# A change to a kernel

A Trainium2 kernel in raw Bass. Each change is traced through the code before it is run; then its result is given, and at the end why.

## The inputs

From the reference program:

~~~python
kernel_name = 'mk_audio_tower_d1_tok_audfeat768_r4_b19ad9'
~~~

The reference program's inputs, by name, type and shape:

~~~text
x: float32 [32, 125, 192]
L0_tok_w: float32 [192, 1]
L0_tok_b: float32 [1]
L0_attn_w_qkv: float32 [576, 192]
L0_attn_b_qkv: float32 [576]
L0_attn_w_proj: float32 [192, 192]
L0_attn_b_proj: float32 [192]
L0_attn_sw_qkv: float32 [576]
L0_attn_sw_proj: float32 [192]
L0_attn_s_a1: float32 [1]
L0_attn_s_attn: float32 [1]
L0_attn_s_a2: float32 [1]
L0_attn_s_a3: float32 [1]
L0_ffn_scale: float32 [192]
L0_ffn_gate_w: float32 [16, 192]
L0_ffn_gate_b: float32 [16]
L0_ffn_w1: float32 [16, 192, 384]
L0_ffn_b1: float32 [16, 384]
L0_ffn_w2: float32 [16, 192, 192]
L0_ffn_b2: float32 [16, 192]
~~~

## The kernel

This version passes the check below. Parts that the changes do not touch are left out, as marked.

~~~python
from contextlib import ExitStack
import numpy as np
import concourse.bass as bass
from concourse import mybir
ALU = mybir.AluOpType
ACT = mybir.ActivationFunctionType
AX = mybir.AxisListType.X
F32 = mybir.dt.float32
F16 = mybir.dt.float16
BF16 = mybir.dt.bfloat16
I8 = mybir.dt.int8
I16 = mybir.dt.int16
I32 = mybir.dt.int32
U16 = mybir.dt.uint16
B, N, C = 32, 125, 192
KEEP = 88
H, DH = 12, 16
E, FF = 16, 192
T = B * KEEP
TT = T // 128
NQ = B // 4
NT = 3 * NQ
MAIN = 96
# ... lines 24 to 33 stand in the diff
RATIO_M = float(np.float32((4.0 / 3.0) * (1.0 - 2.0 ** -9) * (1.0 + 2.0 ** -20))) * 2.0 ** 112
def audio_tower(nc, x, tok_w, tok_b, w_qkv, b_qkv, w_proj, b_proj, sw_qkv, sw_proj, s_a1, s_attn,
                s_a2, s_a3, ffn_scale, gate_w, gate_b, w1, b1, w2, b2, out):
    ctx = ExitStack()
    with ctx:
# ... lines 39 to 42 left out
        def sem(name):
            return ctx.enter_context(nc.semaphore(name))
        out_rows = out.rearrange("b n c -> (b n) c")
        base_dram = nc.dram_tensor("base_rows", (T, C), F32, kind="Internal").ap()
        arena = sb("arena", [128, B * C], F32)
        used = [0]
        def carve(shape, dt, size):
            count = int(np.prod(shape)) * size
            words = (count + 3) // 4
            view = arena[:, used[0]:used[0] + words].bitcast(dt) if dt != F32 else arena[:, used[0]:used[0] + words]
            used[0] += words
            if len(shape) == 2:
                return view.rearrange("p (a b) -> p a b", a=shape[0])
            if len(shape) == 3:
                return view.rearrange("p (a b c) -> p a b c", a=shape[0], b=shape[1])
            return view
# ... lines 59 to 70 left out
        w1s = sb("w1s", [128, 4, E, 2 * FF], F16)
        w2s = sb("w2s", [128, 4, E, C], F16)
        tT = sb("tT", [128, 3, T], F16)
        tE = sb("tE", [128, T], F16)
        fwT = sb("fwT", [MAIN, T], F16)
# ... lines 76 to 100 left out
        idh = sb("idh", [128, 128], F16)
# ... lines 102 to 127 left out
        b2s = sb("b2s", [MAIN, C], F16)
        stage_in = [stage, tT[:, :, :].rearrange("p a b -> p (a b)").bitcast(F32)[:, 0:3072].rearrange("p (e x) -> p e x", e=2)]
        w_nat = tE[0:MAIN, :].bitcast(F32)[:, 0:6 * C].rearrange("p (j c) -> p j c", j=6)
        wp_nat = fwT[:, :].bitcast(F32)[:, 0:2 * C].rearrange("p (j c) -> p j c", j=2)
        w_i8 = fwT[:, :].bitcast(I8)[:, 1536:1536 + 6 * C].rearrange("p (j c) -> p j c", j=6)
        wp_i8 = fwT[:, :].bitcast(I8)[:, 2688:2688 + 2 * C].rearrange("p (j c) -> p j c", j=2)
        w_wide = pTs[0:MAIN, :, :].rearrange("p a b -> p (a b)").bitcast(F16).rearrange("p (j c) -> p j c", j=6)
        wp_wide = S_w[0:MAIN, :, :].rearrange("p a b -> p (a b)").bitcast(BF16)[:, 0:768].rearrange("p (j h d) -> p j h d", j=2, h=H)
        junk = [buf[0:N, :, :].rearrange("p a b -> p (a b)")[:, C * i:C * i + C] for buf in (S_sq, S_e) for i in range(5)]
        diag = [buf[0:N, :, :].rearrange("p a b -> p (a b)").bitcast(F32)[:, 0:4 * N].rearrange("p (b n) -> p b n", b=4)
                for buf in (S_g, S_rho, S_rb, S_ratio)]
# ... lines 139 to 152 stand in the diff
        tw = pTs[:, :, :].rearrange("p a b -> p (a b)")[:, 0:3 * 2 * C].bitcast(F16).rearrange("p (i c) -> p i c", i=3)
        used[0] = 0
        based = [carve([3, C], F32, 4) for _ in range(2)]
        flat = stage[:, :, :].rearrange("p a b -> p (a b)")
        offs = [0]
        def cut(width):
            offs[0] += TT * width
            return flat[:, offs[0] - TT * width:offs[0]].rearrange("p (t w) -> p t w", t=TT)
        gates, marked = cut(E + 8), cut(E + 8)
        best, keep4 = cut(8), cut(8)
        fw, fw2, fwq = cut(E), cut(E), cut(E)
# ... lines 164 to 167 left out
        pS = pb("pS", [128, 4, 512], F32)
        pP = pb("pP", [128, 2, 1024], BF16)
        pO = pb("pO", [128, 512], F32)
        pX = pb("pX", [128, 512], F32)
# ... lines 172 to 174 left out
        xsel_ps = [pS[:, 2 * i:2 * i + 2, :].rearrange("p b (t c) -> p (b t) c", t=2)[:, 0:3, 0:C] for i in range(2)]
        bc_ps = [pO[:, 0:4 * N].rearrange("p (b n) -> p b n", b=4), pX[:, 0:4 * N].rearrange("p (b n) -> p b n", b=4)]
        wT_ps = [pP[:, i, :].bitcast(F16) for i in range(2)]
        wpT_ps = pS[:, 3, :].bitcast(BF16)[:, 0:HC * C].rearrange("p (c n) -> p c n", c=HC)
        xT_ps = pX[:, 0:C].bitcast(F16).rearrange("p (k n) -> p k n", k=3)
        v_ps = pX[0:MAIN, 0:2 * C].rearrange("p (b c) -> p b c", b=2)
        first_ps = [pX] + [pS[:, j, :] for j in range(4)] + [pO]
        v_first = [bank[0:MAIN, 0:2 * C].rearrange("p (b c) -> p b c", b=2) for bank in (pX, pS[:, 0, :])]
# ... lines 183 to 191 stand in the diff
            norm1 high1 low1 pool_steps xT_tail xr_filled xr_drained qk_cast v_8 v_cast
            scores_ready u_ready max_ready w_ready g_ready rho_ready pow_ready sq_ready e_ready
            sum_ready sum1_ready ln_ready y_ready ratio_ready rb_ready p_ready pT_ready pTs_ready o_ready
            o8_ready oq_ready proj_ready pr_a pr_b resid stats2
            dve_chain root2 var2 ssq2 base_ready base_saved norm2 scaled2 high2 low2 tT_filled tT_drained te_copied coeffs
# ... lines 197 to 209 stand in the diff
            return kf[:, col:col + 1]
        def low_halves(eng, pairs, full, done):
            eng.tensor_tensor(pairs[:, :, C:256], full[:, :, CA:C], pairs[:, :, CA:C], ALU.subtract).then_inc(done, 1)
            eng.tensor_tensor(pairs[:, :, 256:384], full[:, :, 0:CA], pairs[:, :, 0:CA], ALU.subtract).then_inc(done, 1)
        def tile_slots(eng, slot):
            for st in range(3):
                slot(st, st, st // 3)
            with eng.Fori(0, 2) as i:
                for st in range(3, 9):
# ... lines 219 to 232 stand in the diff
            def small(dst, src):
                sp.dma_start(dst, src, allow_slow_non_contiguous=True).then_inc(s["small_loaded"], 16)
            sp.dma_start(wtok[:, :], tok_w.rearrange("c o -> o c").partition_broadcast(N) if False else
                         tok_w.rearrange("c o -> (o c)").partition_broadcast(N)).then_inc(s["tok_loaded"], 16)
            for g in range(4):
                sp.dma_start(x_in[:, 8 * g:8 * g + 8, :],
# ... lines 239 to 241 left out
            sp.dma_start(w_nat, w_qkv.rearrange("(j p) c -> p j c", p=MAIN)).then_inc(s["nat_loaded"], 16)
            sp.dma_start(wp_nat, w_proj.rearrange("(j p) c -> p j c", p=MAIN)).then_inc(s["nat_loaded"], 16)
# ... lines 244 to 250 left out
            sp.wait_ge(s["pads_zeroed"], 2)
# ... lines 252 to 255 left out
            sp.wait_ge(s["extra_zero"], 1)
            gT = gate_w.rearrange("e c -> c e")
            for dst, src in ((extra[:, 0:E], gT[0:CA]), (extra[0:CB, E:2 * E], gT[CA:C]),
# ... lines 259 to 263 left out
                sp.dma_start(dst, src, allow_slow_non_contiguous=True).then_inc(s["extra_loaded"], 16)
            def load_pair(r, e):
                st, two = stage_in[r], bass.ds(e, 2)
                loads = [(st[:, :, 0:384], w1[two, 0:CA, :]), (st[:, :, 768:960], w2[two, 0:CA, :])]
                for p in (0, 64):
                    loads += [(st[p:p + CB, :, 384:768], w1[two, CA:C, :]), (st[p:p + CB, :, 960:1152], w2[two, CA:C, :])]
                for dst, src in loads:
                    sp.dma_start(dst, src.rearrange("e k f -> k e f")).then_inc(stage_loaded[r], 16)
                for p in (64, 96):
                    sp.dma_start(st[p:p + 1, :, 1152:1536], b1[two, :].unsqueeze(0)).then_inc(stage_loaded[r], 16)
            sp.wait_ge(s["zeroed"], 7)
            for r in range(2):
# ... lines 276 to 282 stand in the diff
                sp.wait_ge(s["base_ready"], 3 * (q + 1))
                row = 4 * KEEP * q
                sp.dma_start(base_dram[row:row + 3 * KEEP].rearrange("(i p) c -> p i c", p=KEEP),
                             based[r][0:KEEP, :, :]).then_inc(base_saved[r], 16)
                row += 3 * KEEP
                sp.dma_start(base_dram[row:row + 64].rearrange("(i p) c -> p i c", p=TAIL),
                             based[r][MAIN:128, 0:2, :]).then_inc(base_saved[r], 16)
                sp.dma_start(base_dram[row + 64:row + KEEP],
# ... lines 291 to 312 stand in the diff
            pool.memset(qkB[:, :], 0.0).then_inc(s["pads_zeroed"], 1)
            pool.memset(extra[:, :], 0.0).then_inc(s["extra_zero"], 1)
            for t in (idf, idh, idb):
# ... lines 316 to 326 left out
            for t in (WA, WD, stage[:, :, 1152:1536], stage_in[1][:, :, 1152:1536], vq[0], vq[1], wp_wide):
                pool.memset(t[tuple([slice(None)] * len(t.shape))], 0.0).then_inc(s["zeroed"], 1)
            def low_extra():
                pool.wait_ge(s["extra_high"], 4)
                for done, (dst, a, b) in enumerate(((gws[:, 1, :], extra[:, 0:E], gws[:, 0, :]),
                                                    (gws[0:CB, 3, :], extra[0:CB, E:2 * E], gws[0:CB, 2, :]),
                                                    (gws[96:128, 3, :], extra[96:128, 2 * E:3 * E], gws[96:128, 3, :]),
# ... lines 334 to 349 stand in the diff
                for j in range(4):
                    b = 4 * g + j
                    pool.wait_ge(s["ranked"], b + 1)
# ... lines 353 to 373 left out
            def settled():
                pool.sem_inc(s["pool_steps"], 1)
# ... lines 376 to 391 left out
            def slot(st, n, q):
                i, rn = st % 3, (st // 3 + 1) % 2
                if 2 <= st <= NT + 1:
                    pool.wait_ge(s["o8_ready"], n - 1)
                    if st >= 3:
                        pool.wait_ge(s["proj_ready"], n - 2)
                    settled()
                    pool.tensor_copy(oq[:, :], o8[:, :]).then_inc(s["oq_ready"], 1)
                if st == 22:
                    pool.wait_ge(s["nat8"], 8)
                    pool.wait_ge(s["oq_ready"], n - 1)
                    pool.memset(tE[64:128, :], 0.0).then_inc(s["te_ones"], 1)
                    for m, p in enumerate((64, 96)):
                        pool.wait_ge(s["te_ones"], m + 1)
# ... lines 406 to 413 stand in the diff
                    if i == 2:
                        cast_v(q + 1, rn, 0)
                        cast_v(q + 1, rn, 1)
                if i == 2 and st // 3 + 2 < NQ:
                    low_x(q + 2)
            tile_slots(pool, slot)
            for q in range(NQ):
                pool.wait_ge(s["scaled2"], q + 1)
                pool.wait_ge(s["high2"], q + 1)
                low_halves(pool, tw, ts_, s["low2"])
            pool.wait_ge(s["te_ones"], 3)
# ... lines 425 to 430 stand in the diff
            act.wait_ge(s["nat8"], 8)
            act.activation(w_wide[:, :, 0:C], w_i8, ACT.Copy).then_inc(s["nat_wide"], 1)
            act.activation(w_wide[:, :, C:256], w_i8[:, :, CA:C], ACT.Copy).then_inc(s["nat_wide"], 1)
            for j in range(2):
                act.activation(wp_wide[:, j, :, 0:DH], wp_i8[:, j, :].rearrange("p (h d) -> p h d", d=DH),
                               ACT.Copy).then_inc(s["nat_wide"], 1)
            act.wait_ge(s["wt_ps"], 3)
            for dst, src in ((WA, wT_ps[0]), (WD, wT_ps[1])):
                act.activation(dst[:, 0:768].rearrange("p (g d) -> p g d", d=32)[:, :, 0:DH],
                               src[:, 0:2 * C].rearrange("p (g d) -> p g d", d=DH), ACT.Copy).then_inc(s["wt_done"], 1)
                act.activation(dst[:, 768:768 + C], src[:, 2 * C:3 * C], ACT.Copy).then_inc(s["wt_done"], 1)
            act.activation(WpT[:, :, :], wpT_ps, ACT.Copy).then_inc(s["wt_done"], 1)
            def high_extra():
                act.wait_ge(s["extra_scaled"], 1)
                for dst, src in ((gws[:, 0, :], extra[:, 0:E]), (gws[:, 2, :], extra[:, E:2 * E]),
                                 (gws[64:128, 3, :], extra[64:128, 2 * E:3 * E]), (b2s[:, :], extra[0:MAIN, 3 * E:])):
# ... lines 447 to 462 stand in the diff
                if q == 0:
                    high_extra()
                if q == 1:
                    st = stage_in[0]
                    act.wait_ge(s["consts"], 1)
                    act.wait_ge(stage_loaded[0], 128)
                    act.activation(st[64:128, :, 1152:1344], st[64:128, :, 1152:1344], ACT.Copy, scale=WS)
                    act.activation(st[64:128, :, 1344:1536], st[64:128, :, 1344:1536], ACT.Identity, scale=WS,
                                   bias=one_ws[64:128, :]).then_inc(s["bias_scaled"], 1)
                    act.activation(st[:, :, 0:1152], st[:, :, 0:1152], ACT.Copy, scale=WS).then_inc(s["stage_scaled"], 1)
# ... lines 473 to 477 left out
            def high_x(q):
                act.wait_ge(s["norm1"], 3 * q + 3)
                act.activation(xw[:, :, 0:C], xn[:, :, :], ACT.Copy).then_inc(s["high1"], 1)
# ... lines 481 to 486 left out
            def quant_scores(n):
                act.wait_ge(s["scores_ready"], n + 1)
                act.activation(u_all, s_all, ACT.Identity, scale=k(K_UQ)).then_inc(s["u_ready"], 1)
# ... lines 490 to 495 left out
            def slot(st, n, q):
# ... lines 497 to 506 left out
                if 2 <= st <= NT + 1:
# ... lines 508 to 510 left out
                    act.activation(o8[:, :], pO[:, 0:384], ACT.Identity, scale=k(K_CO)).then_inc(s["o8_ready"], 1)
# ... lines 512 to 542 left out
                if st < NT:
                    act.wait_ge(s["ln_ready"], n + 1)
                    act.activation(S_sq[:, :, :], S_sq[:, :, :], ACT.Exp, scale=-1.0).then_inc(s["y_ready"], 1)
# ... lines 546 to 550 left out
            def base_rows(q):
                r = q % 2
                act.wait_ge(s["coeffs"], 1)
                if q >= 2:
                    act.wait_ge(base_saved[r], 48 * (q // 2))
# ... lines 556 to 559 left out
            def last_rows(q):
                act.wait_ge(s["tT_drained"], 6 * q + 6)
                act.activation(tE[0:CB, 4 * KEEP * q:4 * KEEP * (q + 1)], tT[0:CB, 2, 4 * KEEP * q:4 * KEEP * (q + 1)],
                               ACT.Copy).then_inc(s["te_copied"], 1)
            for q in range(NQ):
# ... lines 565 to 567 left out
                act.activation(tw[:, :, 0:C], ts_[:, :, :], ACT.Copy).then_inc(s["high2"], 1)
# ... lines 569 to 578 left out
            for col in (0, 64):
                act.activation(fwide[:, :, col:col + E], fw2[:, :, :], ACT.Copy).then_inc(s["fw_high"], 1)
            for g in range(3):
                act.wait_ge(s["fwT_filled"], g + 1)
# ... lines 583 to 606 stand in the diff
            def link(ins):
                chain[0] += 1
                ins.then_inc(s["dve_chain"], 1)
                dve.wait_ge(s["dve_chain"], chain[0])
# ... lines 611 to 620 left out
            dve.tensor_scalar(scoreb[:, :], score[:, :], sc[0:N, 0:1], None, ALU.add).then_inc(s["score_ready"], 1)
# ... lines 622 to 731 left out
            def slot(st, n, q):
# ... lines 733 to 780 left out
                if st < NT:
                    dve.wait_ge(s["g_ready"], n + 1)
                    dve.wait_ge(s["sq_ready"], n)
                    dve.scalar_tensor_tensor(S_rho[:, :, :], S_g[:, :, :], k(K_X), S_w[:, :, :], ALU.mult,
                                             ALU.subtract).then_inc(s["rho_ready"], 1)
                    dve.wait_ge(s["e_ready"], n)
                    dve.tensor_scalar(S_pow[:, :, :], S_g[:, :, :], 127.0, 128.0, ALU.add, ALU.mult).then_inc(s["pow_ready"], 1)
# ... lines 788 to 792 left out
                if st >= 3:
                    dve.wait_ge(s["pr_b"], n - 2)
                    dve.scalar_tensor_tensor(xsel[:, m, :], pr8[:, :], sc[:, 4:5], xsel[:, m, :], ALU.mult,
                                             ALU.add).then_inc(s["resid"], 1)
# ... lines 797 to 803 left out
                if st < NT:
# ... lines 805 to 812 left out
                    dve.tensor_reduce(esum[:, :], S_e[:, :, :], AX, ALU.add).then_inc(s["sum_ready"], 1)
# ... lines 814 to 818 left out
            for n in range(NT):
                ins = dve.bn_aggr(mv2[:, n, :], stb[:, n, :])
            link(ins)
            mean, var = mv2[:, :, 0], mv2[:, :, 1]
            dve.tensor_scalar(rs[:, 0, :], var, LN_EPS, None, ALU.add).then_inc(s["var2"], 1)
# ... lines 824 to 827 left out
            dve.tensor_scalar(rs[:, 3, :], rs[:, 3, :], LN_EPS, None, ALU.add).then_inc(s["ssq2"], 1)
            dve.wait_ge(s["root2"], 2)
            link(dve.reciprocal(rs[:, 5, :], rs[:, 4, :]))
# ... lines 831 to 837 stand in the diff
                    dve.wait_ge(s["tT_filled"], n + 1)
                    at = 4 * KEEP * q + KEEP * i
                    dve.tensor_copy(tT[:, :, at:at + KEEP], tT_ps[n % 2][:, :, 0:KEEP]).then_inc(s["tT_drained"], 1)
                    at = 4 * KEEP * q + 3 * KEEP + TAIL * i
                    m = min(TAIL, KEEP - TAIL * i)
                    dve.tensor_copy(tT[:, :, at:at + m], tT_ps[n % 2][:, :, MAIN:MAIN + m]).then_inc(s["tT_drained"], 1)
            for q in range(NQ):
# ... lines 845 to 855 left out
                                  ALU.mult).then_inc(s["scaled2"], 1)
                if q:
                    evac_tT(q - 1)
# ... lines 859 to 865 stand in the diff
            dve.tensor_scalar(gates[:, :, 0:E], gate_psum, 1.0 / (XS * WS), None, ALU.mult).then_inc(s["gates_ready"], 1)
            dve.wait_ge(s["gates_ready"], 1)
            for t in range(TT):
                ins = dve.max(best[:, t, :], gates[:, t, 0:E])
            ins.then_inc(s["best_ready"], 1)
# ... lines 871 to 874 left out
            for t in range(TT):
                ins = dve.match_replace(out=marked[:, t, :], in_to_replace=keep4[:, t, :], in_values=gates[:, t, :],
                                        imm_value=POS)
            ins.then_inc(s["marked_ready"], 1)
            dve.tensor_tensor(fw[:, :, :], gates[:, :, 0:E], best[:, :, 0:1].broadcast_to([128, TT, E]),
                              ALU.subtract).then_inc(s["gsub"], 1)
            dve.wait_ge(s["marked_ready"], 1)
            link(dve.tensor_scalar(fwq[:, :, :], marked[:, :, 0:E], POS, None, ALU.is_equal))
            dve.wait_ge(s["gexp"], 1)
            link(dve.tensor_tensor(fw[:, :, :], fw2[:, :, :], fwq[:, :, :], ALU.mult))
            link(dve.tensor_reduce(fsum[:, :], fw[:, :, :], AX, ALU.add))
# ... lines 886 to 935 stand in the diff
            def gather(g):
                pe.wait_ge(s["picked"], 4 * g + 4)
                if g >= 2:
                    pe.wait_ge(s["evac_x"], g - 1)
                for i in range(3):
                    pe.matmul(xsel_ps[g % 2][0:MAIN, i, :], pick[g % 2][:, i, :], x_in[:, 4 * g + i, :],
                              start=True, stop=True)
                    ins = pe.matmul(xsel_ps[g % 2][MAIN:128, i, :], pick[g % 2][:, 3, TAIL * i:TAIL * i + TAIL],
                                    x_in[:, 4 * g + 3, :], start=True, stop=True)
                ins.then_inc(s["gathered"], 1)
            for g in range(NQ):
# ... lines 947 to 952 left out
                if g == 1:
                    pe.wait_ge(s["nat_wide"], 4)
                    for kind in range(2):
                        for j in range(6):
                            ins = pe.transpose(wT_ps[kind][:, MAIN * j:MAIN * j + MAIN],
                                               w_wide[:, j, 128 * kind:128 * kind + 128], idh[0:MAIN, 0:MAIN])
                        ins.then_inc(s["wt_ps"], 1)
                    for c in range(HC):
                        for j in range(2):
                            ins = pe.transpose(wpT_ps[:, c, MAIN * j:MAIN * j + MAIN],
                                               wp_wide[:, j, 4 * c:4 * c + 4, :].rearrange("p h d -> p (h d)"), idb[0:MAIN, 0:MAIN])
                    ins.then_inc(s["wt_ps"], 1)
# ... lines 965 to 970 left out
            pe.wait_ge(s["evac_x"], NQ)
            pe.wait_ge(s["ranked"], B)
            def transpose_x(q, i):
                pe.wait_ge(s["xr_drained"], 11 * q + i)
                src = xw[:, i, :]
                pe.transpose(xT_ps[:, 0, :], src[:, 0:CA], idh[:, :])
                pe.transpose(xT_ps[:, 1, :], src[:, 256:384], idh[:, :])
                pe.transpose(xT_ps[:, 2, :], src[:, CA:CA + 128], idh[:, :]).then_inc(s["xr_filled"], 1)
            def project_qk(q, c, bank=pX):
                pe.wait_ge(s["xr_drained"], 11 * q + (3 + c) if bank is pX else 3)
                pe.wait_ge(s["xT_tail"], 3 * q + 3)
                for kind, W in enumerate((WA, WA, WD)):
                    ins = pe.matmul(bank[:, 0:384], W[:, 128 * c:128 * c + 128], xT[:, kind, :],
                                    start=kind == 0, stop=kind == 2)
                ins.then_inc(s["xr_filled"], 1)
            def project_v(q, h, bank=v_ps):
                pe.wait_ge(s["xr_drained"], 11 * q + (9 + h) if bank is v_ps else 9)
                for b in range(2):
                    i = 2 * h + b
                    for kind, W in enumerate((WA, WA, WD)):
                        ins = pe.matmul(bank[:, b, :], xT[:, kind, MAIN * i:MAIN * i + MAIN], W[:, 768:768 + C], start=kind == 0, stop=kind == 2)
                ins.then_inc(s["xr_filled"], 1)
            def scores(n, Q, i, r):
                pe.wait_ge(s["qk_cast"], 6 * Q + 6)
                pe.wait_ge(s["u_ready"], n)
                for c in range(HC):
                    for rows, at, m, b in ((slice(0, MAIN), MAIN * i, MAIN, i),
                                           (slice(MAIN, 128), 3 * MAIN + TAIL * i, TAIL, 3)):
                        for j in range(4):
                            blk = slice(32 * j, 32 * j + 32)
                            ins = pe.matmul(pS[rows, j, KEEP * c:KEEP * c + KEEP], qT[r][blk, c, at:at + m],
# ... lines 1002 to 1013 left out
            def slot(st, n, q):
# ... lines 1015 to 1029 left out
                if 1 <= st <= NT:
# ... lines 1031 to 1033 left out
                    for h in range(8):
                        ins = pe.transpose(pP[0:KEEP, 0, 128 * h:128 * h + 128], S_p[:, h, :].bitcast(BF16), idb[:, :])
# ... lines 1036 to 1038 left out
                    for h in range(8, 12):
                        ins = pe.transpose(pP[0:KEEP, 1, 128 * (h - 8):128 * (h - 8) + 128], S_p[:, h, :].bitcast(BF16),
# ... lines 1041 to 1048 left out
                if 2 <= st <= NT + 1:
# ... lines 1050 to 1053 left out
                    for c in range(HC):
                        ins = pe.matmul(proj_ps, oq[:, 128 * c:128 * c + 128], WpT[:, c, :],
                                        start=c == 0, stop=c == HC - 1)
                    ins.then_inc(s["proj_ready"], 1)
                if 1 <= st <= NT:
# ... lines 1059 to 1064 left out
                    for c in range(HC):
                        for j in range(4):
                            for b, lo, hi in ((ip, 0, MAIN), (3, MAIN, 128)):
                                ins = pe.matmul(pO[32 * j:32 * j + 32, 128 * c + lo:128 * c + hi],
                                                vq[rp][0:KEEP, b, 4 * c + j, :], pTs[0:KEEP, 3 * j + c, lo:hi],
                                                start=True, stop=True)
                    ins.then_inc(s["o_ready"], 1)
# ... lines 1072 to 1075 left out
            pe.wait_ge(s["xr_drained"], 11 * NQ)
            for q in range(NQ):
                pe.wait_ge(s["low2"], 2 * q + 2)
                for i in range(3):
# ... lines 1080 to 1082 left out
                    src, dst = tw[:, i, :], tT_ps[n % 2]
                    pe.transpose(dst[:, 0, :], src[:, 0:CA], idh[:, :])
                    pe.transpose(dst[:, 1, :], src[:, 256:384], idh[:, :])
                    pe.transpose(dst[:, 2, :], src[:, CA:CA + 128], idh[:, :]).then_inc(s["tT_filled"], 1)
            pe.wait_ge(s["te_copied"], NQ)
# ... lines 1088 to 1090 left out
            for t in range(TT):
                cols = slice(128 * t, 128 * t + 128)
                for n, (lhs, kind) in enumerate(((tT[:, 0, cols], 0), (tT[:, 0, cols], 1), (tT[:, 1, cols], 0),
                                                 (tT[:, 2, cols], 2), (tE[:, cols], 3))):
                    ins = pe.matmul(gate_psum[:, t, :], lhs, gws[:, kind, :], start=n == 0, stop=n == 4)
            ins.then_inc(s["gate_filled"], 1)
            def transpose_weights():
                pe.wait_ge(s["fw_low"], 1)
                for t in range(TT):
                    if t == 16:
                        pe.wait_ge(s["fwT_ready"], 1)
                    ins = pe.transpose(fwT_psum[t // 8][:, 128 * (t % 8):128 * (t % 8) + 128], fwide[:, t, :], idh[:, :])
# ... lines 1103 to 1155 stand in the diff
_OUTS = [((B, KEEP, C), 'float32')]
def kernel(**inputs):
    import numpy as _np
# ... lines 1159 to 1174 left out
~~~

## The check

Each version is built for the chip and then run in the instruction-level simulator with its race detector on. The run must end, and the outputs must be finite and agree with the reference within bounds. A version can fail by a data race, a semaphore race, a deadlock, NaN or inf, wrong values, a read of memory that it has not written, or a refusal by the build. The simulator fills memory that was never written with NaN and refuses most reads of bytes that still belong to an earlier tile.

## Change 1, to the kernel above

~~~diff
--- before.py
+++ after.py
@@ -24,10 +24,13 @@
 TAIL = 32
 HC = 3
 CA, CB = 128, C - 128
+BLOCK = 256
+NB = T // BLOCK
 XS = 16.0
 WS = 64.0
 LN_EPS = 1e-5
 C0 = 0.35815147
+G7 = 7.0 / (1.0 + float(np.exp(-1.702 * 7.0)))
 TINY = 2.0 ** -60
 NEG = -3.0e38
 POS = 3.0e38
@@ -139,14 +142,15 @@
         pick = [buf[0:N, :, :].rearrange("p a b -> p (a b)").bitcast(F32)[:, 0:4 * MAIN].rearrange("p (b n) -> p b n", b=4)
                 for buf in (S_pow, S_p)]
         used[0] = 0
-        glu = carve([2, FF], F32, 4)
-        lin = [carve([2, FF], F32, 4) for _ in range(2)]
-        gsig = [carve([2, FF], F32, 4) for _ in range(2)]
-        act_f = carve([2, FF], F32, 4)
-        aw = [carve([2, 2 * FF], F16, 2) for _ in range(2)]
-        aT = [carve([2, 384], F16, 2) for _ in range(2)]
-        base_in = [carve([C], F32, 4) for _ in range(2)]
-        res = [carve([C], F32, 4) for _ in range(2)]
+        lin = [carve([2, BLOCK], F32, 4) for _ in range(2)]
+        gsig = [carve([2, BLOCK], F32, 4) for _ in range(2)]
+        act_f = [carve([2, BLOCK], F32, 4) for _ in range(2)]
+        av = [carve([3, BLOCK], F16, 2) for _ in range(2)]
+        high_b = [carve([BLOCK], F16, 2) for _ in range(2)]
+        base_in = carve([2, C], F32, 4)
+        base2 = carve([2, C], F32, 4)
+        acc = carve([2, C], F32, 4)
+        res = carve([2, C], F32, 4)
         assert used[0] <= B * C
         tn = S_sq[:, :, :].rearrange("p a b -> p (a b)")[:, 0:3 * C].rearrange("p (i c) -> p i c", i=3)
         ts_ = S_e[:, :, :].rearrange("p a b -> p (a b)")[:, 0:3 * C].rearrange("p (i c) -> p i c", i=3)
@@ -183,9 +187,11 @@
         tT_ps = [b[:, 0:C].bitcast(F16).rearrange("p (k n) -> p k n", k=3) for b in (pX, pO)]
         gate_psum = pP[:, 0, :].bitcast(F32)[:, 0:TT * E].rearrange("p (t e) -> p t e", t=TT)
         fwT_psum = [b[0:MAIN, :].bitcast(F16) for b in (pX, pO, pX)]
-        hid_ps = [pS[:, 0:2, 0:2 * FF], pS[:, 2:4, 0:2 * FF]]
-        aT_ps = [b[:, 0:384].bitcast(F16).rearrange("p (e n) -> p e n", e=2) for b in (pX, pO)]
-        sum_ps = [pP[:, i, :].bitcast(F32)[:, 0:C] for i in range(2)]
+        hidG = [pS[:, i, 0:BLOCK] for i in range(2)]
+        hidL = [pS[:, 2 + i, 0:BLOCK] for i in range(2)]
+        hidC = [pP[:, i, :].bitcast(F32)[:, 0:BLOCK] for i in range(2)]
+        bias_ps = [pP[:, i, :].bitcast(F32)[:, BLOCK:BLOCK + C] for i in range(2)]
+        y_ps = [bank[:, 0:2 * C].rearrange("p (j c) -> p j c", j=2) for bank in (pX, pO)]
         names = """tok_loaded small_loaded pads_zeroed nat_loaded nat8 nat_wide zeroed wt_ps wt_done consts
             iota_ready masks_ready
             scored score_ready diag_ready bcast tied ranked picked gathered evac_x stat_a stat_b var1 root1 rstd1
@@ -197,13 +203,11 @@
             te_ones stage_scaled bias_scaled stage_high stage_low extra_loaded extra_scaled extra_high extra_low extra_zero
             gate_filled gates_ready best_ready keep_ready marked_ready gsub gexp fw_ready fw_zero fw_high fw_low
             fwT_filled fwT_ready
-            h_ready g_done l_done gs_ready a_ready hi_ready lo_ready aT_filled aTs_ready mm2_done
-            res_ready""".split()
+            h_ready l_done gs_ready a_ready hi_ready lo_ready mm2_done bias_used y_used base_loaded
+            out_stored""".split()
         s = {n: sem(n) for n in names}
         x_loaded = [sem(f"x_loaded{i}") for i in range(4)]
         stage_loaded = [sem(f"stage_loaded{i}") for i in range(2)]
-        base_loaded = [sem(f"base_loaded{i}") for i in range(2)]
-        out_stored = [sem(f"out_stored{i}") for i in range(2)]
         base_saved = [sem(f"base_saved{i}") for i in range(2)]
         K_UQ, K_X, K_IX, K_GB, K_C, K_NB2, K_KK, K_CO, K_TINY, K_LNE = range(10)
         def k(col):
@@ -219,14 +223,15 @@
                     slot(st, i * 6 + st, i * 2 + st // 3)
             for st in range(15, NT + 3):
                 slot(st, st, st // 3)
-        def pair_slots(eng, slot):
-            for st in range(16):
+        COLUMNS = ((0, FF, 0), (FF + CA, 2 * FF, FF), (FF, FF + CA, 2 * CA))
+        def block_slots(eng, slot):
+            for st in range(E):
                 slot(st, st, 0)
-            with eng.Fori(1, TT // 2) as i:
-                for st in range(16):
-                    slot(st + 16, i * 16 + st, i)
-            for st in range(16, 19):
-                slot(st + 16 * (TT // 2 - 1), 8 * TT + st - 16, TT // 2)
+            with eng.Fori(1, NB) as i:
+                for st in range(E):
+                    slot(st + E, i * E + st, i)
+            for st in range(E, E + 3):
+                slot(st + E * (NB - 1), E * NB + st - E, NB)
         block = ctx.enter_context(nc.Block())
         @block.sync
         def _(sp):
@@ -276,7 +281,7 @@
                 load_pair(r, 2 * r)
             with sp.Fori(1, E // 4) as i:
                 for r in range(2):
-                    sp.wait_ge(s["stage_low"], i * 20 + 10 * (r - 1))
+                    sp.wait_ge(s["stage_low"], i * 22 + 11 * (r - 1))
                     load_pair(r, i * 4 + 2 * r)
             for q in range(NQ):
                 r = q % 2
@@ -291,22 +296,20 @@
                              based[r][MAIN:MAIN + KEEP - 64, 2, :]).then_inc(base_saved[r], 16)
             for r in range(2):
                 sp.wait_ge(base_saved[r], 48 * NQ // 2)
-            def load_base(r, t):
-                sp.dma_start(base_in[r], base_dram[bass.ts(t, 128), :]).then_inc(base_loaded[r], 16)
-            def store(r, t, count):
-                sp.wait_ge(s["res_ready"], count)
-                sp.dma_start(out_rows[bass.ts(t, 128), :], res[r]).then_inc(out_stored[r], 16)
-            for r in range(2):
-                sp.sem_inc(out_stored[r], 16)
-                load_base(r, r)
-            with sp.Fori(0, TT // 2 - 1) as i:
-                for r in range(2):
-                    store(r, i * 2 + r, i * 2 + (r + 1))
-                    load_base(r, i * 2 + (r + 2))
-            for r in range(2):
-                store(r, TT - 2 + r, TT - 1 + r)
-            for r in range(2):
-                sp.wait_ge(out_stored[r], 16 * TT // 2 + 16)
+            def load_base(b):
+                sp.dma_start(base_in, base_dram[bass.ts(b, BLOCK), :].rearrange("(j p) c -> p j c", p=128)).then_inc(s["base_loaded"], 16)
+            def store(b):
+                sp.dma_start(out_rows[bass.ts(b, BLOCK), :].rearrange("(j p) c -> p j c", p=128), res).then_inc(s["out_stored"], 16)
+            sp.sem_inc(s["out_stored"], 16)
+            load_base(0)
+            with sp.Fori(1, NB) as i:
+                sp.wait_ge(s["bias_used"], i * 2)
+                load_base(i)
+                sp.wait_ge(s["y_used"], i * 2 * E)
+                store(i - 1)
+            sp.wait_ge(s["y_used"], 2 * E * NB)
+            store(NB - 1)
+            sp.wait_ge(s["out_stored"], 16 * NB + 16)
         @block.gpsimd
         def _(pool):
             pool.memset(qkA[:, :], 0.0).then_inc(s["pads_zeroed"], 1)
@@ -334,16 +337,18 @@
                                                     (b2s[64:MAIN, :], extra[64:MAIN, 3 * E:], b2s[64:MAIN, :]))):
                     pool.wait_ge(s["extra_low"], done)
                     pool.tensor_tensor(dst, a, b, ALU.subtract).then_inc(s["extra_low"], 1)
-            def low_expert(m, e, r, half):
-                st, done = stage_in[r][:, half, :], m * 10 + 5 * half
-                pool.wait_ge(s["stage_high"], m * 3 + 3)
-                for k_, (rows, kind, ws, at, width) in enumerate(((slice(0, 128), 0, w1s, 0, 384), (slice(0, CB), 2, w1s, 384, 384),
-                                                                  (slice(96, 128), 3, w1s, 1152, 384), (slice(0, 128), 0, w2s, 768, C),
-                                                                  (slice(0, CB), 2, w2s, 960, C))):
-                    if k_ or half or not isinstance(m, int) or m:
-                        pool.wait_ge(s["stage_low"], done + k_)
-                    pool.tensor_tensor(ws[rows, min(kind + 1, 3), e, :], st[rows, at:at + width],
-                                       ws[rows, kind, e, :], ALU.subtract).then_inc(s["stage_low"], 1)
+            def low_pair(m, e, r, first):
+                st, two = stage_in[r], bass.ds(e, 2)
+                pool.wait_ge(s["stage_high"], m * 7 + 7)
+                parts = [(slice(0, 128), 0, w1s, a, b - a, to) for a, b, to in COLUMNS]
+                parts += [(slice(0, CB), 2, w1s, 384 + a, b - a, to) for a, b, to in COLUMNS]
+                parts += [(slice(96, 128), 3, w1s, 1152 + a, b - a, to) for a, b, to in COLUMNS]
+                parts += [(slice(0, 128), 0, w2s, 768, C, 0), (slice(0, CB), 2, w2s, 960, C, 0)]
+                for done, (rows, kind, ws, at, width, to) in enumerate(parts):
+                    if done or not first:
+                        pool.wait_ge(s["stage_low"], m * 11 + done)
+                    pool.tensor_tensor(ws[rows, min(kind + 1, 3), two, to:to + width], st[rows, :, at:at + width],
+                                       ws[rows, kind, two, to:to + width], ALU.subtract).then_inc(s["stage_low"], 1)
             def pick_tokens(g):
                 if g >= 2:
                     pool.wait_ge(s["gathered"], g - 1)
@@ -406,8 +411,7 @@
                         pool.memset(tE[p:p + 1, :], XS).then_inc(s["te_ones"], 1)
                     pool.wait_ge(s["te_ones"], 3)
                 if i == 0 and st < NT:
-                    for half in range(2):
-                        low_expert(q, q * 2 + half, st // 3 % 2, half)
+                    low_pair(q, q * 2, st // 3 % 2, st == 0)
                 if st // 3 + 1 < NQ:
                     if i == 1:
                         cast_qk(q + 1, rn)
@@ -425,6 +429,18 @@
             pool.wait_ge(s["fw_high"], 2)
             pool.tensor_tensor(fwide[:, :, 32:32 + E], fw2[:, :, :], fwide[:, :, 0:E],
                                ALU.subtract).then_inc(s["fw_low"], 1)
+            def low_values(st, p, it):
+                r = st % 2
+                if st < E * NB:
+                    pool.wait_ge(s["hi_ready"], p * 3 + 1)
+                    if st >= 1:
+                        pool.wait_ge(s["lo_ready"], p * 2)
+                    pool.tensor_tensor(av[r][:, 1, :], act_f[r][:, 0, :], av[r][:, 0, :], ALU.subtract).then_inc(s["lo_ready"], 1)
+                    pool.wait_ge(s["hi_ready"], p * 3 + 3)
+                    pool.wait_ge(s["lo_ready"], p * 2 + 1)
+                    pool.tensor_tensor(av[r][64:128, 2, :], act_f[r][64:128, 1, :], high_b[r][64:128, :],
+                                       ALU.subtract).then_inc(s["lo_ready"], 1)
+            block_slots(pool, low_values)
         @block.scalar
         def _(act):
             act.wait_ge(s["zeroed"], 7)
@@ -447,16 +463,18 @@
                     act.activation(dst, src, ACT.Copy).then_inc(s["extra_high"], 1)
             def high_bias(m, e, r):
                 act.wait_ge(s["bias_scaled"], m + 1)
-                act.activation(w1s[64:128, 3, bass.ds(e, 2), :], stage_in[r][64:128, :, 1152:1536],
-                               ACT.Copy).then_inc(s["stage_high"], 1)
+                for a, b, to in COLUMNS:
+                    act.activation(w1s[64:128, 3, bass.ds(e, 2), to:to + b - a], stage_in[r][64:128, :, 1152 + a:1152 + b],
+                                   ACT.Copy).then_inc(s["stage_high"], 1)
                 act.wait_ge(s["stage_scaled"], m + 1)
                 act.activation(w2s[:, 0:4:2, bass.ds(e, 2), :].rearrange("p k e f -> p e k f"),
                                stage_in[r][:, :, 768:1152].rearrange("p e (k f) -> p e k f", k=2),
                                ACT.Copy).then_inc(s["stage_high"], 1)
             def high_w1(e, r):
-                act.activation(w1s[:, 0:4:2, bass.ds(e, 2), :].rearrange("p k e f -> p e k f"),
-                               stage_in[r][:, :, 0:768].rearrange("p e (k f) -> p e k f", k=2),
-                               ACT.Copy).then_inc(s["stage_high"], 1)
+                for a, b, to in COLUMNS:
+                    act.activation(w1s[:, 0:4:2, bass.ds(e, 2), to:to + b - a].rearrange("p k e f -> p e k f"),
+                                   stage_in[r][:, :, 0:768].rearrange("p e (k f) -> p e k f", k=2)[:, :, :, a:b],
+                                   ACT.Copy).then_inc(s["stage_high"], 1)
             for q in range(NQ):
                 act.wait_ge(s["gathered"], q + 1)
                 act.activation(xsel[:, 3 * q:3 * q + 3, :], xsel_ps[q % 2], ACT.Copy).then_inc(s["evac_x"], 1)
@@ -583,24 +601,25 @@
                 m = min(8, TT - 8 * g)
                 act.activation(fwT[:, 1024 * g:1024 * g + 128 * m], fwT_psum[g][:, 0:128 * m],
                                ACT.Copy).then_inc(s["fwT_ready"], 1)
-            def pair(st, p, it):
+            def gate_values(st, p, it):
                 r = st % 2
-                if 1 <= st <= 8 * TT:
-                    act.wait_ge(s["a_ready"], 2 * p)
-                    if st >= 3:
-                        act.wait_ge(s["aT_filled"], p - 2)
-                    act.activation(aw[1 - r][:, :, 0:FF], act_f, ACT.Copy).then_inc(s["hi_ready"], 1)
-                if st < 8 * TT:
-                    act.wait_ge(s["g_done"], p + 1)
+                if st < E * NB:
+                    act.wait_ge(s["h_ready"], p + 1)
                     if st >= 2:
-                        act.wait_ge(s["a_ready"], 2 * p - 2)
-                    act.activation(gsig[r], glu, ACT.Gelu_apprx_sigmoid).then_inc(s["gs_ready"], 1)
-                if 2 <= st <= 8 * TT + 1:
-                    act.wait_ge(s["aT_filled"], p - 1)
-                    if st >= 4:
-                        act.wait_ge(s["mm2_done"], p - 3)
-                    act.activation(aT[r], aT_ps[r], ACT.Copy).then_inc(s["aTs_ready"], 1)
-            pair_slots(act, pair)
+                        act.wait_ge(s["a_ready"], p * 2 - 2)
+                    act.activation(gsig[r][:, 0, :], hidG[r], ACT.Gelu_apprx_sigmoid,
+                                   scale=1.0 / (XS * WS)).then_inc(s["gs_ready"], 1)
+                    act.activation(gsig[r][64:128, 1, :], hidC[r][0:64, :], ACT.Gelu_apprx_sigmoid,
+                                   scale=1.0 / (XS * WS)).then_inc(s["gs_ready"], 1)
+                    if st >= 2:
+                        act.wait_ge(s["mm2_done"], p - 1)
+                        act.wait_ge(s["lo_ready"], p * 2 - 2)
+                    act.wait_ge(s["a_ready"], p * 2 + 1)
+                    act.activation(av[r][:, 0, :], act_f[r][:, 0, :], ACT.Copy).then_inc(s["hi_ready"], 1)
+                    act.wait_ge(s["a_ready"], p * 2 + 2)
+                    act.activation(high_b[r][64:128, :], act_f[r][64:128, 1, :], ACT.Copy).then_inc(s["hi_ready"], 1)
+                    act.activation(av[r][0:64, 2, :], act_f[r][64:128, 1, :], ACT.Copy).then_inc(s["hi_ready"], 1)
+            block_slots(act, gate_values)
         @block.vector
         def _(dve):
             chain = [0]
@@ -831,7 +850,7 @@
             link(dve.scalar_tensor_tensor(rs[:, 5, :], rs[:, 5, :], XS, rs[:, 2, :], ALU.mult, ALU.mult))
             link(dve.scalar_tensor_tensor(rs[:, 0, :], mean, -1.0, rs[:, 2, :], ALU.mult, ALU.mult))
             dve.tensor_scalar(rs[:, 1, :], rs[:, 2, :], 1.0, None, ALU.add).then_inc(s["coeffs"], 1)
-            dve.wait_ge(s["stage_low"], 5 * E)
+            dve.wait_ge(s["stage_low"], 11 * E // 2)
             def evac_tT(q):
                 for i in range(3):
                     n = 3 * q + i
@@ -859,7 +878,7 @@
             evac_tT(NQ - 1)
             dve.wait_ge(s["scaled2"], NQ)
             dve.wait_ge(s["norm2"], NT)
-            dve.wait_ge(s["stage_low"], 5 * E)
+            dve.wait_ge(s["stage_low"], 11 * E // 2)
             dve.memset(fwide[:, :, :], 0.0).then_inc(s["fw_zero"], 1)
             link(dve.memset(gates[:, :, E:], NEG))
             dve.wait_ge(s["gate_filled"], 1)
@@ -886,50 +905,45 @@
             link(dve.reciprocal(frec[:, :], fsum[:, :]))
             link(dve.tensor_tensor(fwq[:, :, :], fw[:, :, :], frec[:, :].unsqueeze(2).broadcast_to([128, TT, E]), ALU.mult))
             dve.tensor_scalar(fw2[:, :, :], fwq[:, :, :], 256.0, None, ALU.mult).then_inc(s["fw_ready"], 1)
-            link(dve.tensor_scalar(fwq[:, :, :], fwq[:, :, :], 0.25, None, ALU.mult))
-            def finish_tile(tpar, t, iters):
-                dve.wait_ge(s["mm2_done"], t * 8 + 8)
-                dve.wait_ge(base_loaded[tpar], iters * 16 + 16)
-                dve.wait_ge(out_stored[tpar], iters * 16 + 16)
-                dve.scalar_tensor_tensor(res[tpar], sum_ps[tpar], 2.0 ** -14, base_in[tpar], ALU.mult,
-                                         ALU.add).then_inc(s["res_ready"], 1)
-            def pair(st, p, it):
-                r = st % 2
-                if 1 <= st <= 8 * TT:
-                    t = it * 2 + (st % 16) // 8 - (st % 8 == 0)
-                    dve.wait_ge(s["gs_ready"], p)
-                    dve.wait_ge(s["l_done"], p)
+            link(dve.tensor_scalar(fwq[:, :, :], fwq[:, :, :], 1.0 / (XS * WS * WS), None, ALU.mult))
+            def expert_values(st, p, it):
+                r, k_ = st % 2, st % E
+                if st >= 3:
+                    e, b = (st - 3) % E, it if k_ >= 3 else it - 1
+                    dve.wait_ge(s["mm2_done"], p - 2)
+                    if e == 0:
+                        dve.wait_ge(s["bias_used"], b * 2 + 2)
+                    if e == E - 1:
+                        dve.wait_ge(s["out_stored"], b * 16 + 16)
+                    if st >= 4:
+                        dve.wait_ge(s["y_used"], p * 2 - 6)
+                    for j in range(2):
+                        dve.scalar_tensor_tensor((res if e == E - 1 else acc)[:, j, :], y_ps[1 - r][:, j, :],
+                                                 fwq[:, b * 2 + j, e:e + 1], (base2 if e == 0 else acc)[:, j, :],
+                                                 ALU.mult, ALU.add).then_inc(s["y_used"], 1)
+                if st < E * NB:
+                    dve.wait_ge(s["h_ready"], p + 1)
                     if st >= 2:
-                        dve.wait_ge(s["hi_ready"], p - 1)
-                        dve.wait_ge(s["lo_ready"], 2 * p - 2)
-                    for e in range(2):
-                        ee = 2 * ((st - 1) % 8) + e
-                        dve.scalar_tensor_tensor(act_f[:, e, :], gsig[1 - r][:, e, :], fwq[:, t, ee:ee + 1],
-                                                 lin[1 - r][:, e, :], ALU.mult, ALU.mult).then_inc(s["a_ready"], 1)
-                if st < 8 * TT:
-                    dve.wait_ge(s["h_ready"], p + 1)
-                    dve.wait_ge(s["gs_ready"], p)
-                    dve.tensor_scalar(glu, hid_ps[r][:, :, 0:FF], 1.0 / (XS * WS), 7.0, ALU.mult,
-                                      ALU.min).then_inc(s["g_done"], 1)
-                if 1 <= st <= 8 * TT:
-                    dve.wait_ge(s["a_ready"], 2 * p)
-                    dve.wait_ge(s["hi_ready"], p)
-                    low_halves(dve, aw[1 - r], act_f, s["lo_ready"])
-                if st < 8 * TT:
+                        dve.wait_ge(s["a_ready"], p * 2 - 2)
+                    dve.tensor_scalar(lin[r][:, 0, :], hidL[r], -6.0 * XS * WS, 8.0 * XS * WS, ALU.max,
+                                      ALU.min).then_inc(s["l_done"], 1)
+                    dve.tensor_scalar(lin[r][64:128, 1, :], hidC[r][64:128, :], -6.0 * XS * WS, 8.0 * XS * WS, ALU.max,
+                                      ALU.min).then_inc(s["l_done"], 1)
                     if st >= 2:
-                        dve.wait_ge(s["a_ready"], 2 * p - 2)
-                    dve.tensor_scalar(lin[r], hid_ps[r][:, :, FF:2 * FF], -6.0 * XS * WS, 8.0 * XS * WS, ALU.max,
-                                      ALU.min).then_inc(s["l_done"], 1)
-                if st == 12:
-                    finish_tile(0, 0, 0)
-                elif st % 16 == 4 and 16 < st < 8 * TT:
-                    finish_tile(1, it * 2 - 1, it - 1)
-                elif st % 16 == 12 and st < 8 * TT:
-                    finish_tile(0, it * 2, it)
+                        dve.wait_ge(s["hi_ready"], p * 3 - 3)
+                        dve.wait_ge(s["lo_ready"], p * 2 - 2)
+                    for m, rows in enumerate((slice(0, 128), slice(64, 128))):
+                        dve.wait_ge(s["gs_ready"], p * 2 + (m + 1))
+                        dve.wait_ge(s["l_done"], p * 2 + (m + 1))
+                        dve.scalar_tensor_tensor(act_f[r][rows, m, :], gsig[r][rows, m, :], G7, lin[r][rows, m, :], ALU.min,
+                                                 ALU.mult).then_inc(s["a_ready"], 1)
+                    if k_ in (1, 2):
+                        dve.wait_ge(s["base_loaded"], it * 16 + 16)
+                        dve.scalar_tensor_tensor(base2[:, k_ - 1, :], bias_ps[r], 1.0 / (256.0 * WS), base_in[:, k_ - 1, :],
+                                                 ALU.mult, ALU.add).then_inc(s["bias_used"], 1)
             for r in range(2):
                 dve.wait_ge(base_saved[r], 48 * NQ // 2)
-            pair_slots(dve, pair)
-            finish_tile(1, TT - 1, TT // 2 - 1)
+            block_slots(dve, expert_values)
         @block.tensor
         def _(pe):
             pe.wait_ge(s["masks_ready"], 5)
@@ -1103,53 +1117,40 @@
                     if t % 8 == 7 or t == TT - 1:
                         ins.then_inc(s["fwT_filled"], 1)
                 pe.wait_ge(s["fwT_ready"], 3)
-            pe.wait_ge(s["stage_low"], 5 * E)
-            def pair(st, p, it):
-                r = st % 2
-                if st < 8 * TT:
-                    t = it * 2 + (st % 16) // 8
+            pe.wait_ge(s["stage_low"], 11 * E // 2)
+            def products(st, p, it):
+                r, k_ = st % 2, st % E
+                if st == 1:
+                    transpose_weights()
+                if st < E * NB:
                     if st >= 2:
-                        pe.wait_ge(s["l_done"], p - 1)
-                        pe.wait_ge(s["g_done"], p - 1)
-                    for e in range(2):
-                        ee = 2 * (st % 8) + e
-                        for n, (lhs, kind) in enumerate(((tT[:, 0, bass.ts(t, 128)], 0), (tT[:, 0, bass.ts(t, 128)], 1),
-                                                         (tT[:, 1, bass.ts(t, 128)], 0), (tT[:, 2, bass.ts(t, 128)], 2),
-                                                         (tE[:, bass.ts(t, 128)], 3))):
-                            ins = pe.matmul(hid_ps[r][:, e, :], lhs, w1s[:, kind, ee, :], start=n == 0, stop=n == 4)
+                        pe.wait_ge(s["l_done"], p * 2 - 2)
+                        pe.wait_ge(s["gs_ready"], p * 2 - 2)
+                    if k_ in (3, 4):
+                        pe.wait_ge(s["bias_used"], it * 2 + (k_ - 2))
+                    if k_ in (1, 2):
+                        pe.matmul(bias_ps[r], fwT[:, bass.ts(it * 2 + (k_ - 1), 128)], b2s[:, :], start=True, stop=True)
+                    cols = bass.ts(it, BLOCK)
+                    for window, dst in enumerate((hidG[r], hidC[r], hidL[r])):
+                        for n, (kind, rhs) in enumerate(((0, tT[:, 0, cols]), (0, tT[:, 1, cols]), (1, tT[:, 0, cols]),
+                                                         (2, tT[:, 2, cols]), (3, tE[:, cols]))):
+                            ins = pe.matmul(dst, w1s[:, kind, k_, 128 * window:128 * window + 128], rhs, start=n == 0,
+                                            stop=n == 4)
                     ins.then_inc(s["h_ready"], 1)
-                if st == 2:
-                    transpose_weights()
-                if 2 <= st <= 8 * TT + 1:
-                    pe.wait_ge(s["hi_ready"], p - 1)
-                    pe.wait_ge(s["lo_ready"], 2 * p - 2)
+                if 2 <= st <= E * NB + 1:
+                    e = (st - 2) % E
+                    pe.wait_ge(s["hi_ready"], p * 3 - 3)
+                    pe.wait_ge(s["lo_ready"], p * 2 - 2)
                     if st >= 4:
-                        pe.wait_ge(s["aTs_ready"], p - 3)
-                    for e in range(2):
-                        src = aw[r][:, e, :]
-                        dst = aT_ps[r][:, e, :].rearrange("p (k n) -> p k n", k=3)
-                        pe.transpose(dst[:, 0, :], src[:, 0:CA], idh[:, :])
-                        pe.transpose(dst[:, 1, :], src[:, 256:384], idh[:, :])
-                        ins = pe.transpose(dst[:, 2, :], src[:, CA:CA + 128], idh[:, :])
-                    ins.then_inc(s["aT_filled"], 1)
-                if st >= 3:
-                    pst = st - 3
-                    tpar = (pst // 8) % 2
-                    if pst % 8 == 0:
-                        if pst >= 16:
-                            pe.wait_ge(s["res_ready"], it * 2 + (tpar - 1))
-                        pe.matmul(sum_ps[tpar], fwT[:, bass.ts(it * 2 + tpar, 128)], b2s[:, :], start=True, stop=False)
-                    pe.wait_ge(s["aTs_ready"], p - 2)
-                    for e in range(2):
-                        ee = 2 * (pst % 8) + e
-                        src = aT[1 - r][:, e, :].rearrange("p (k n) -> p k n", k=3)
-                        last = pst % 8 == 7 and e == 1
+                        pe.wait_ge(s["y_used"], p * 2 - 6)
+                    for j in range(2):
+                        tok = slice(128 * j, 128 * j + 128)
                         for n, (lhs, kind, rows) in enumerate(((0, 0, 128), (0, 1, 128), (1, 0, 128), (2, 2, 128),
                                                                (2, 3, CB))):
-                            ins = pe.matmul(sum_ps[tpar], src[0:rows, lhs, :], w2s[0:rows, kind, ee, :], start=False,
-                                            stop=last and n == 4)
+                            ins = pe.matmul(y_ps[r][:, j, :], av[r][0:rows, lhs, tok], w2s[0:rows, kind, e, :],
+                                            start=n == 0, stop=n == 4)
                     ins.then_inc(s["mm2_done"], 1)
-            pair_slots(pe, pair)
+            block_slots(pe, products)
 _INS = ['x', 'L0_tok_w', 'L0_tok_b', 'L0_attn_w_qkv', 'L0_attn_b_qkv', 'L0_attn_w_proj', 'L0_attn_b_proj',
         'L0_attn_sw_qkv', 'L0_attn_sw_proj', 'L0_attn_s_a1', 'L0_attn_s_attn', 'L0_attn_s_a2', 'L0_attn_s_a3',
         'L0_ffn_scale', 'L0_ffn_gate_w', 'L0_ffn_gate_b', 'L0_ffn_w1', 'L0_ffn_b1', 'L0_ffn_w2', 'L0_ffn_b2']
~~~

### Trace

1. The diff in order.
 - Constants BLOCK=256, NB=T/256=2816/256=11, and G7.
 - Arena carves: lin, gsig, act_f, av, high_b, base_in, base2, acc, res replace the old set.
 - PSUM names: hidG and hidL in pS, hidC and bias_ps in pP, y_ps in pX and pO.
 - Semaphores: base_loaded and out_stored become single; bias_used and y_used are new; g_done, aT_filled, aTs_ready and res_ready go.
 - COLUMNS and block_slots replace pair_slots.
 - SP: stage_low counts 22 and 11; block-sized loads and stores.
 - Pool: low_pair and low_values.
 - ACT: high_bias and high_w1 by column ranges; gate_values.
 - DVE: stage_low 88; fwq scale; expert_values.
 - PE: products, with transpose_weights moved from st 2 to st 1.

2. Slot numbering. block_slots gives st=0..15 with it=0, then i=1..10 with p=16i+st, then three slots with p=176..178, st=176..178, it=11. In the tail k_=0,1,2 give e=13,14,15 and b=it-1=10. In the loop k_=0 gives e=13 of the earlier block. Consistent.

3. Weight columns. COLUMNS send source 0:192 to 0, 320:384 to 192 and 192:320 to 256. Window 0 holds gate features 0..127, window 1 holds gate 128..191 beside linear 128..191, window 2 holds linear 0..127. That matches hidG, hidC[0:64] with hidC[64:128], and hidL. The counts are 3 bias + 1 w2 + 3 w1 = 7 increments of stage_high per pair, and 3+3+3+2 = 11 of stage_low, so 8 pairs give 88 = 11*E//2. These counts close.

4. SP counts. load_base(i) waits bias_used 2i, which is both halves of block i-1 consumed, so base_in has one owner. store(i-1) waits y_used 32i, which is sixteen experts times two halves times i blocks. DVE waits out_stored 16b+16 before writing res at e=15: the initial 16 plus b finished stores. For b=0 that is met by sp.sem_inc; for b=10 it needs 176, met once store 9 lands. The final wait is 16*11+16=192. No cycle appears: load_base(i) is issued before store(i-1), and block i needs that load at k_=1 and that store only at e=15.

5. Accumulation in SBUF. At slot p the entry wait is y_used 2p-6, which is every earlier half done, so acc at e-1 is complete before e reads it. base2 is written at k_=1,2 and read at k_=3 behind bias_used 2b+2. It is overwritten a block later on the same queue, after many completed waits. Closed.

6. PSUM at the entry of the new loop. Question: which of the new banks still hold something when PE reaches slot 0? The views are
 `gate_psum = pP[:, 0, :].bitcast(F32)[:, 0:TT * E]` and
 `hidC = [pP[:, i, :].bitcast(F32)[:, 0:BLOCK] for i in range(2)]`.
 pP[:, 0, :] is 1024 bf16 = 2 KiB, one bank. With TT=22 and E=16, gate_psum covers fp32 columns 0..351; hidC[0] covers 0..255 of the same bank on all 128 partitions.

7. PE order around it. The router matmuls end in `ins.then_inc(s["gate_filled"], 1)`. Then comes `pe.wait_ge(s["stage_low"], 11 * E // 2)`, met by Pool's weight work, which the router products do not feed. Then block_slots runs products(0, 0, 0): `if st == 1: transpose_weights()` is false, `if st >= 2` is false, k_=0 skips both bias branches. PE goes straight to fifteen matmuls, of which window 1 writes hidC[0] with `start=n == 0`.

8. The reader. DVE does `dve.wait_ge(s["gate_filled"], 1)` and then `dve.tensor_scalar(gates[:, :, 0:E], gate_psum, 1.0 / (XS * WS), ...)` with gates_ready. PE must be asked whether it waits on gates_ready or anything later before slot 0's matmuls. The first such wait is `pe.wait_ge(s["fw_low"], 1)` inside transpose_weights, which runs at st=1, after slot 0's products. Before the change slot 0 wrote only hid_ps in pS, and pP was first rewritten by sum_ps at st=3, behind transpose_weights at st=2. That protection no longer stands in front of the first write.

9. Consequence. The DVE read and PE's writes of pP bank 0, all quadrants, start from the same gate_filled point with nothing between them. The Trainium skill's PSUM page says two engines on one bank and quadrant at once raise a collision, and that reads then return wrong data. The write may also replace gate logits before they are read. No later wait repairs it.

10. Arena at the entry. based is carved from 0 as two of 3*192=576 words, so based[1] is words 576..1151. The new lin takes 0..1023 and gsig[0] starts at 1024, so gsig[0][:, 0, 0:128] lies on based[1], row i=2, columns 64..191. The old layout put gsig at 384+768=1152, just clear. The last save of based[1] (q=7) is known complete only by base_saved 192. SP and DVE wait for that; gate_values waits h_ready 1, which PE raises without any such chain. The printed ACT wait, 48*(q//2), reaches only 144. ACT's lines 569 to 578 are left out, so a wait there cannot be excluded. This is a second unordered pair on the printed lines.

11. Remaining new accesses. y_ps in pX and pO first appears at st=2, after transpose_weights ends with fwT_ready 3, so fwT_psum is drained. bias_ps shares a pP bank with hidC[r]: at st=1 PE writes both in order, and DVE reads bias_ps[1] after h_ready 2. PE's next writes to those banks, at k_=3 and 4, wait bias_used, l_done and gs_ready. Each lin, gsig and hidC partition slice starts at 0 or 64. ACT's hidC read and DVE's hidC read of one bank use partitions 0:64 and 64:128, different quadrants. av[r] rewrites wait mm2_done p-1, which covers slot p-2. These close.

12. Forecast. The certain fault is the unguarded first write of hidC[0] over gate_psum, reached on every schedule at slot 0; the gsig overlap on based[1] comes after it. Both are unordered accesses to one memory, so the run should be stopped as a data race before values are compared.

Verdict before the run: it fails with a data race (chance of passing: 4 in 100).

### Result

The version failed with a data race.

~~~text
PsumBankConflict: PSUM bank conflict (core 0): DVE READ(pP) and the earlier PE WRITE(pP) both use PSUM bank 4, partitions 0-31, and nothing orders them: the earlier instruction is PE instruction #2090 and engine DVE is only synchronized with PE instructions through #2080.
Prior Instruction I-7888 :  PE Matmult out=[dt.float32@pP_set:[[1024, 128], [1, 256]]] in=[dt.float16@tE_set:[[2816, 128], [1, 256]], dt.float16@w1s_set+18560:[[24576, 128], [1, 128]]] start_tensor_calc=False stop_tensor_calc=True tile_size=(128, 128) tile_position=(0, 0) 
Current Instruction I-4667 : DVE TensorScalarPtr wait:S[gate_filled]>=1 out=[dt.float32@stage_set:[[3072, 128], [24, 22], [1, 16]]] in=[dt.float32@pP_set:[[1024, 128], [1, 352]], 0.0009765625] op0=AluOpType.mult reverse0=False op1=AluOpType.bypass reverse1=False apply_transpose=False is_tensor_scalar_addr=False is_scalar_tensor_tensor=False is_tensor_tensor_scan=False negate_second_output=False  update:S[gates_ready]++1
~~~

## Trying a fix

Steps 6 to 9 found it: `w1s_set+18560` is kind 3, expert 0, window 1, so PE #2090 ends slot 0's hidC[0] group, unordered against DVE's gate_psum read. PE needs gates_ready first. Step 10's slip, gsig[0] over based[1], is mended with ACT waits on base_saved.

~~~diff
--- before.py
+++ after.py
@@ -620,4 +620,6 @@
                     act.activation(high_b[r][64:128, :], act_f[r][64:128, 1, :], ACT.Copy).then_inc(s["hi_ready"], 1)
                     act.activation(av[r][0:64, 2, :], act_f[r][64:128, 1, :], ACT.Copy).then_inc(s["hi_ready"], 1)
+            for r in range(2):
+                act.wait_ge(base_saved[r], 48 * NQ // 2)
             block_slots(act, gate_values)
         @block.vector
@@ -1119,4 +1121,5 @@
                 pe.wait_ge(s["fwT_ready"], 3)
             pe.wait_ge(s["stage_low"], 11 * E // 2)
+            pe.wait_ge(s["gates_ready"], 1)
             def products(st, p, it):
                 r, k_ = st % 2, st % E
~~~

gates_ready is raised when the only printed read of gate_psum completes, and that read needs only gate_filled, which PE has already raised, so no cycle forms. The ACT waits ask for 192 per semaphore, the full total of the saves, whose rows ACT has produced earlier; a wait in the left-out lines would only make them redundant. The remaining risk is a later fault that the first one hid: an arena overlap in left-out lines or values outside the bounds. Chance of passing: 83 in 100.

The patched version passed the check.

The run confirms that the patched version passes; it was not run on a chip. The `gates_ready` wait cures the fault but gives up overlap: placed before window 1, it would leave the `hidG[0]` products free. No run tested the ACT waits alone, and `gsig` needs only `base_saved[1]`. "needs only gate_filled" is false: `dve.wait_ge(s["stage_low"], 11 * E // 2)` also precedes that read, though without a cycle. That ACT produced the rows rests on left-out lines.

## Why change 1 failed

The deciding rule is that two engines must not touch one PSUM bank and quadrant unordered. The checker's message states it, and the Trainium skill's PSUM page says a chip raises `PSUM_COLLISION` and readers mostly get wrong data. Here the logits could also be overwritten, so a chip would be harmed. Before the change, `pP` was first rewritten behind `transpose_weights`, whose `fw_low` wait follows the gate read.

The trace in hindsight. The trace's forecast was right. Steps 6 to 8 decided it, and they hold. Step 10's overlap of `gsig[0][:, 0, :]` (words 1024..1279) with `based[1]` (576..1151) is correct arithmetic, but whether a wait stood in the left-out ACT lines stays open: the first run stopped at the PSUM conflict, and the patched version was run with both hunks together. In it ACT waits `base_saved` at 192 for both buffers before `block_slots`, so that pair is ordered whatever the left-out lines hold.

To carry over. When a rewritten loop moves an output into a PSUM bank and quadrant that another engine may still be accessing for an earlier phase, check that the first write is ordered after that access, directly or through a chain of waits, since the old order may have come from a later slot's wait.
